# A change to a kernel

A Trainium2 kernel in raw Bass for eight cores. Each change is traced through the code before it is run; then its result is given, and at the end why.

## The inputs

From the reference program:

~~~python
kernel_name = 'mk_seq_postln_d1_jaxref_r8_d8bcbc'
_drawn_inputs = setup_inputs
def setup_inputs(seed: int=0):
    np.random.seed(seed)
    _w = jnp.asarray
    def _L0_attn_setup():
        import jax, jax.numpy as jnp
        import numpy as np
        NUM_HEADS = 16
        key = jax.random.key(seed)
        ks = jax.random.split(key, 5)
        B, S, D = (2, 256, 128)
        q = jax.random.normal(ks[0], (B, S, D), dtype=jnp.float32)
        k = jax.random.normal(ks[1], (B, S, D), dtype=jnp.float32)
        v = jax.random.normal(ks[2], (B, S, D), dtype=jnp.float32)
        in_w = jax.random.normal(ks[3], (3 * D, D), dtype=jnp.float32) * 0.02
        qkv_bias = jnp.zeros((3 * D,), dtype=jnp.float32)
        out_w = jax.random.normal(ks[4], (D, D), dtype=jnp.float32) * 0.02
        out_b = jnp.zeros((D,), dtype=jnp.float32)
        return {'q': q, 'k': k, 'v': v, 'in_w': in_w, 'qkv_bias': qkv_bias, 'out_w': out_w, 'out_b': out_b}
    _L0_attn_in = _L0_attn_setup()
    def _L0_ffn_setup():
        import jax, jax.numpy as jnp
        import numpy as np
        DIM = 128
        HIDDEN = 384
        SCALE = 1.0 / 127.0
        def _dequant(w_int, dtype):
            return w_int.astype(dtype) * jnp.asarray(SCALE, dtype)
        key = jax.random.key(seed)
        k_x, k_g, k_u, k_d = jax.random.split(key, 4)
        x = jax.random.normal(k_x, (4, 256, DIM), dtype=jnp.float32)
        w_gate = jax.random.randint(k_g, (HIDDEN, DIM), -127, 128, dtype=jnp.int32)
        w_up = jax.random.randint(k_u, (HIDDEN, DIM), -127, 128, dtype=jnp.int32)
        w_down = jax.random.randint(k_d, (DIM, HIDDEN), -127, 128, dtype=jnp.int32)
        return {'x': x, 'w_gate': w_gate, 'w_up': w_up, 'w_down': w_down}
    _L0_ffn_in = _L0_ffn_setup()
    _d = {'L0_attn_q': _L0_attn_in['q'], 'L0_attn_k': _L0_attn_in['k'], 'L0_attn_v': _L0_attn_in['v'], 'L0_attn_in_w': _L0_attn_in['in_w'], 'L0_attn_qkv_bias': _L0_attn_in['qkv_bias'], 'L0_attn_out_w': _L0_attn_in['out_w'], 'L0_attn_out_b': _L0_attn_in['out_b'], 'L0_ffn_w_gate': _L0_ffn_in['w_gate'], 'L0_ffn_w_up': _L0_ffn_in['w_up'], 'L0_ffn_w_down': _L0_ffn_in['w_down']}
    _x0 = _d['L0_attn_q']
    _d['L0_attn_q'] = jax.random.normal(jax.random.fold_in(jax.random.key(seed), 1), (8, 512, 128), dtype=_x0.dtype)
    del _x0
    return _d
def setup_inputs(seed=0):
    import zlib
    import numpy as np
    out = dict(_drawn_inputs(seed))
    spreads = {'L0_attn_qkv_bias': (0.0, 0.1), 'L0_attn_out_b': (0.0, 0.1)}
    factors = {'L0_attn_in_w': 8.0}
    for name, (base, spread) in spreads.items():
        noise = np.random.default_rng([zlib.crc32(name.encode()), seed]).standard_normal(out[name].shape)
        drawn = base * np.exp(spread * noise) if base else spread * noise
        out[name] = jnp.asarray(drawn.astype(out[name].dtype))
    for name, factor in factors.items():
        out[name] = (out[name] * factor).astype(out[name].dtype)
    return out
~~~

## The kernel

This version passes the check below.

~~~python
from contextlib import ExitStack
import numpy as np
import concourse.bass as bass
from concourse import mybir
from concourse.bass_utils import run_bass_kernel_spmd
ALU = mybir.AluOpType
ACT = mybir.ActivationFunctionType
AX = mybir.AxisListType
F32 = mybir.dt.float32
BF16 = mybir.dt.bfloat16
I32 = mybir.dt.int32
NCORES = 8
P = 128
S = 512
D = 128
H = 16
HD = D // H
HID = 384
C = HID // P
J = 4
G = H // J
HALVES = 2
HALF = S // HALVES
NT = HALF // P
KT = S // P
UNITS = HALVES * G
TILES = NT * J
PAIRS = H // 2
SLOTS = 8
SHIFT_SLOTS = 2
Q_PART, K_PART = (0, 0, 0, 1, 1, 2), (0, 1, 2, 0, 1, 0)
Q_SLOT, K_SLOT = (2, 5, 7), (2, 3, 4)
PARTS = 3
HEAD_ROWS = HD * SLOTS
SHIFT_ROWS = 2 * TILES
OROWS = 32
BANKS = 3
LEAD, GROWTH = 12, 4
DIRECT = 0, UNITS - 1
GATE_STEPS = ((UNITS - 2, 7), (UNITS - 1, 0), (UNITS - 1, 1))
TANH_STEPS = ((UNITS - 1, 1), (UNITS - 1, 2), (UNITS - 1, 4))
EPS = 1e-5
WEIGHT_SCALE = 1.0 / 127.0
SCORE_SCALE = 1.0 / float(HD) ** 0.5
TWO_ONES = float(np.uint32(0x3F803F80).view(np.float32))
WQ, WK, BIAS_Q, BIAS_K, ONES, FIRST = 0, P, 2 * P, 2 * P + 1, 2 * P + 2, 2 * P + 3
WV, WO, V_BIAS, IDENT, O_BIAS, LATER = 0, P, 2 * P, 3 * P, 4 * P, 4 * P + 1
def build_program():
    nc = bass.Bass("TRN2", target_bir_lowering=False)
    first_in = nc.dram_tensor("first_in", [P, FIRST], F32, kind="ExternalInput").ap()
    xT_in = nc.dram_tensor("xT_in", [P, S], F32, kind="ExternalInput").ap()
    later_in = nc.dram_tensor("later_in", [P, LATER], F32, kind="ExternalInput").ap()
    pick_in = nc.dram_tensor("pick_in", [P, 2, 2, PARTS, P], BF16, kind="ExternalInput").ap()
    ffn_in = nc.dram_tensor("ffn_in", [P, 3, HID], I32, kind="ExternalInput").ap()
    out = nc.dram_tensor("out", [S, D], F32, kind="ExternalOutput").ap()
    out_rows = out.rearrange("(h t p) d -> h p t d", h=HALVES, p=P)
    with ExitStack() as ctx:
        def sb(name, shape, dt=F32):
            return ctx.enter_context(nc.sbuf_tensor(name, shape, dt))
        def sem(name):
            return ctx.enter_context(nc.semaphore(name))
        first = sb("first", [P, FIRST])
        xT = sb("xT", [P, S])
        later = sb("later", [P, LATER])
        pick = sb("pick", [P, 2, 2, PARTS, P], BF16)
        w_int = sb("w_int", [P, 3, HID], I32)
        w_ffn = sb("w_ffn", [P, 3, HID])
        eps = sb("eps", [P, NT])
        minus_half = sb("minus_half", [P, NT])
        q_rest, k_rest = sb("q_rest", [P, S]), sb("k_rest", [P, S])
        q_parts, k_parts = sb("q_parts", [P, SLOTS, S], BF16), sb("k_parts", [P, SLOTS, S], BF16)
        q_stack = sb("q_stack", [P, HALVES, G, 2, HALF], BF16)
        k_stack = sb("k_stack", [P, PAIRS, S], BF16)
        warm = sb("warm", [P, S], BF16)
        primer = sb("primer", [P, 1])
        v_rows = sb("v_rows", [P, KT, P])
        v_ones = sb("v_ones", [P, G, KT, J, OROWS])
        neg_max = sb("neg_max", [P, 2, 2, TILES // 2])
        ident_bf = sb("ident_bf", [P, P], BF16)
        max_parts = sb("max_parts", [P, 2, 2, 2, TILES // 2], BF16)
        max_spread = sb("max_spread", [P, TILES // 2, P], BF16)
        shift_parts = sb("shift_parts", [SHIFT_ROWS, 2, P], BF16)
        probs = sb("probs", [P, 2, J, S])
        o_raw = sb("o_raw", [P, 2, HALF])
        recip = sb("recip", [P, 2, NT, J])
        o_rows = sb("o_rows", [P, HALVES, NT, P])
        oT = sb("oT", [P, HALVES, HALF])
        xT_biased = sb("xT_biased", [P, S])
        x1, result = (sb(name, [P, HALVES, NT, P]) for name in ("x1", "result"))
        norm1, norm2 = ([sb(f"{name}{k}", [P, HALVES, NT, *width]) for name, width in
                         (("stats", (6,)), ("mean_var", (2,)), ("var_eps", ()), ("rstd", ()))] for k in (1, 2))
        x1T = sb("x1T", [P, HALVES, HALF])
        tanh, gated = sb("tanh", [P, C, HALF]), sb("gated", [P, C, HALF])
        hidden = sb("hidden", [P, HALVES, C, HALF])
        ps_a = ctx.enter_context(nc.psum_tensor("ps_a", [P, BANKS, S], F32))
        ps_b = ctx.enter_context(nc.psum_tensor("ps_b", [P, BANKS, S], F32))
        ps_o = ctx.enter_context(nc.psum_tensor("ps_o", [P, S], F32))
        ps_m = ctx.enter_context(nc.psum_tensor("ps_m", [P, S], F32))
        first_loaded, xT_loaded, later_loaded = sem("first_loaded"), sem("xT_loaded"), sem("later_loaded")
        pick_loaded = sem("pick_loaded")
        ffn_loaded = sem("ffn_loaded")
        warm_set = sem("warm_set")
        slots_set, ones_set, const_set = sem("slots_set"), sem("ones_set"), sem("const_set")
        q_made, k_made, v_made = sem("q_made"), sem("k_made"), sem("v_made")
        q_first, k_first = sem("q_first"), sem("k_first")
        q_rested, k_rested = sem("q_rested"), sem("k_rested")
        q_second, k_second = sem("q_second"), sem("k_second")
        q_split, k_split = sem("q_split"), sem("k_split")
        q_late_split, q_late_repeated = sem("q_late_split"), sem("q_late_repeated")
        q_repeated, k_repeated = sem("q_repeated"), sem("k_repeated")
        q_picked, k_picked = sem("q_picked"), sem("k_picked")
        q_stacked, k_stacked = sem("q_stacked"), [sem(f"k_stacked{p}") for p in range(2)]
        q_filled = [[sem(f"q_filled{half}_{p}") for p in range(PAIRS)] for half in range(HALVES)]
        k_filled = [sem(f"k_filled{p}") for p in range(PAIRS)]
        shift_filled = [sem(f"shift_filled{u}") for u in range(UNITS)]
        v_kept, v_filled = sem("v_kept"), sem("v_filled")
        w_scaled, x_bias_added = sem("w_scaled"), sem("x_bias_added")
        a_scored, a_reduced = sem("a_scored"), sem("a_reduced")
        max_split, shift_turned, shift_kept = sem("max_split"), sem("shift_turned"), sem("shift_kept")
        ident_made, spread_set = sem("ident_made"), sem("spread_set")
        b_scored, exp_done, pv_done = sem("b_scored"), sem("exp_done"), sem("pv_done")
        o_kept, o_turned, recip_made, o_rows_made = sem("o_kept"), sem("o_turned"), sem("recip_made"), sem("o_rows_made")
        rows_turned, rows_kept, out_made = sem("rows_turned"), sem("rows_kept"), sem("out_made")
        stats1, stats2, mv1, mv2 = sem("stats1"), sem("stats2"), sem("mv1"), sem("mv2")
        var1, var2, rstd1, rstd2 = sem("var1"), sem("var2"), sem("rstd1"), sem("rstd2")
        x1_made, x1T_made, x1T_kept = sem("x1_made"), sem("x1T_made"), sem("x1T_kept")
        gate_made, up_made, tanh_done = sem("gate_made"), sem("up_made"), sem("tanh_done")
        gated_done, hidden_done, down_made = sem("gated_done"), sem("hidden_done"), sem("down_made")
        result_made, stored = sem("result_made"), sem("stored")
        ident = later[:, IDENT:IDENT + P]
        y1 = ((ps_a[:, 0, 0:P], ps_a[:, 1, 0:P]), (ps_m[:, 0:P], ps_o[:, 0:P]))
        y2 = ps_a[:, 0, 0:P], ps_a[:, 1, 0:P]
        up_banks = ps_o, ps_m, ps_a[:, 2, :]
        def place(u):
            return divmod(u, G)
        def head(g, j):
            return (J * g + j) // 2, j % 2
        def scored_by(m):
            return min(UNITS * TILES, LEAD + m + min(m, GROWTH))
        block = ctx.enter_context(nc.Block())
        @block.sync
        def _(sp):
            sp.dma_start(first[:, :], first_in).then_inc(first_loaded, 16)
            sp.dma_start(pick[:, :, :, :, :], pick_in).then_inc(pick_loaded, 16)
            sp.dma_start(later[:, :], later_in).then_inc(later_loaded, 16)
            sp.dma_start(w_int[:, :, :], ffn_in).then_inc(ffn_loaded, 16)
            def fill_q(half, p):
                sp.dma_start(q_stack[:, half, p // 2, p % 2, :],
                             q_parts[2 * HD * p:2 * HD * (p + 1), :, HALF * half:HALF * (half + 1)]
                             ).then_inc(q_filled[half][p], 16)
            def fill_k(p):
                sp.dma_start(k_stack[:, p, :], k_parts[2 * HD * p:2 * HD * (p + 1), :, :]).then_inc(k_filled[p], 16)
            def fill_shift(u):
                half, g = place(u)
                sp.wait_ge(shift_kept, u)
                for hh in range(2):
                    row = HEAD_ROWS * hh
                    sp.dma_start(q_stack[row:row + SHIFT_SLOTS, half, g, :, :].rearrange("c j s -> c (j s)"),
                                 shift_parts[TILES * hh:TILES * (hh + 1), u % 2, :]).then_inc(shift_filled[u], 16)
            sp.wait_ge(slots_set, 2)
            for p in range(2, PAIRS):
                if p == 2:
                    sp.wait_ge(k_repeated, 2)
                    sp.wait_ge(k_split, 2)
                fill_k(p)
                if p == 2:
                    sp.wait_ge(q_repeated, 2)
                    sp.wait_ge(q_split, 1)
                fill_q(0, p)
            fill_shift(1)
            sp.wait_ge(q_late_repeated, 2)
            sp.wait_ge(q_late_split, 1)
            for g in range(G):
                fill_q(1, 2 * g)
                fill_q(1, 2 * g + 1)
                fill_shift(g + 2)
            fill_shift(2 * G - 2)
            for half in range(HALVES):
                sp.wait_ge(result_made, half + 1)
                sp.dma_start(out_rows[half], result[:, half, :, :]).then_inc(stored, 16)
            sp.wait_ge(stored, 16 * HALVES)
        @block.tensor
        def _(pe):
            pe.wait_ge(warm_set, 1)
            def keep_warm_in(bank, count):
                for _ in range(count):
                    pe.matmul(bank, warm[:, 0:P], warm[:, :], start=True, stop=True)
            keep_warm_in(ps_a[:, 0, :], 8)
            pe.wait_ge(first_loaded, 16)
            pe.wait_ge(xT_loaded, 16)
            cols = [slice(HALF * n, HALF * (n + 1)) for n in range(2)]
            for n in range(2):
                pe.matmul(ps_b[:, n, 0:HALF], first[:, WK:WK + P], xT[:, cols[n]], start=True, stop=True
                          ).then_inc(k_made, 1)
            for n, bank in enumerate((ps_b[:, 2, :], ps_o)):
                pe.matmul(bank[:, 0:HALF], first[:, WQ:WQ + P], xT[:, cols[n]], start=True, stop=True
                          ).then_inc(q_made, 1)
            pe.wait_ge(pick_loaded, 16)
            for part, ready in enumerate((k_first, k_second, k_split)):
                pe.wait_ge(ready, 2)
                for p in range(2):
                    last = pe.matmul(ps_a[:, 2 * p, :], pick[:, 1, p, part, :], k_parts[:, K_SLOT[part], :],
                                     start=(part == 0), stop=(part == PARTS - 1))
            last.then_inc(k_picked, 1)
            for ready in (q_first, q_second, q_split):
                pe.wait_ge(ready, 1)
            for p in range(2):
                for part in range(PARTS):
                    last = pe.matmul(ps_a[:, 1, cols[p]], pick[:, 0, p, part, :],
                                     q_parts[:, Q_SLOT[part], cols[0]],
                                     start=(part == 0), stop=(part == PARTS - 1))
            last.then_inc(q_picked, 1)
            pe.wait_ge(later_loaded, 16)
            for t in range(KT):
                last = pe.matmul(ps_m[:, t * P:(t + 1) * P], xT[:, t * P:(t + 1) * P], later[:, WV:WV + P],
                                 start=True, stop=True)
            last.then_inc(v_made, 1)
            def score_a(n):
                u, a = divmod(n, TILES)
                (half, g), (t, j) = place(u), divmod(a, J)
                p, hh = head(g, j)
                rows = slice(HEAD_ROWS * hh, HEAD_ROWS * (hh + 1))
                if n < BANKS:
                    pe.wait_ge(k_stacked[p], 1)
                    pe.wait_ge(q_stacked, 1)
                elif u > 0 and t == 0 and j % 2 == 0:
                    pe.wait_ge(q_filled[half][p], 16)
                    if half == 0:
                        pe.wait_ge(k_filled[p], 16)
                if n >= BANKS:
                    pe.wait_ge(a_reduced, n - BANKS + 1)
                pe.matmul(ps_a[:, n % BANKS, :], q_stack[rows, half, g, j // 2, P * t:P * (t + 1)],
                          k_stack[rows, p, :], start=True, stop=True).then_inc(a_scored, 1)
            def score_b(m):
                u, b = divmod(m, TILES)
                (half, g), (kp, j) = place(u), divmod(b, J)
                p, hh = head(g, j)
                rows = slice(HEAD_ROWS * hh, HEAD_ROWS * (hh + 1))
                if b == 0:
                    pe.wait_ge(shift_filled[u], 2 if u in DIRECT else 32)
                if m >= BANKS:
                    pe.wait_ge(exp_done, m - BANKS + 1)
                else:
                    pe.wait_ge(*((k_rested, 1), (k_rested, 2), (q_rested, 1))[m])
                for i in range(2):
                    k0 = P * (2 * kp + i)
                    last = pe.matmul(ps_b[:, m % BANKS, HALF * i:HALF * (i + 1)], k_stack[rows, p, k0:k0 + P],
                                     q_stack[rows, half, g, j // 2, :], start=True, stop=True)
                last.then_inc(b_scored, 1)
            def weigh_values(u, kt):
                half, g = place(u)
                kp, i = divmod(kt, 2)
                if i == 0:
                    pe.wait_ge(exp_done, TILES * u + J * (kp + 1))
                if kt == 0:
                    pe.wait_ge(v_filled, g + 1)
                    if u == 0:
                        pe.wait_ge(q_rested, 2)
                    else:
                        pe.wait_ge(o_kept, u)
                for j in range(J):
                    last = pe.matmul(ps_o[OROWS * j:OROWS * (j + 1), 0:HALF], v_ones[:, g, kt, j, :],
                                     probs[:, kp, j, HALF * i:HALF * (i + 1)], start=(kt == 0), stop=(kt == KT - 1))
                if i == 1:
                    last.then_inc(pv_done, 1)
            def turn_shift(u, free):
                pe.wait_ge(max_split, 2 * u + 2)
                pe.wait_ge(*free)
                if u in DIRECT:
                    for n in range(TILES // 2):
                        last = pe.matmul(ps_m[:, P * n:P * (n + 1)], max_spread[:, n, :], ident_bf[:, :],
                                         start=True, stop=True)
                else:
                    last = pe.matmul(ps_m[0:SHIFT_ROWS, 0:P], max_parts[:, u % 2, :, :, :]
                                     .rearrange("p h c n -> p (h c n)"), ident_bf[:, :], start=True, stop=True)
                last.then_inc(shift_turned, 1)
            def turn_outputs(u, free):
                pe.wait_ge(o_kept, u + 1)
                pe.wait_ge(*free)
                for t in range(NT):
                    last = pe.transpose(ps_m[:, t * P:(t + 1) * P], o_raw[:, u % 2, t * P:(t + 1) * P], ident)
                last.then_inc(o_turned, 1)
            def turn_rows(half, bank, free):
                pe.wait_ge(o_rows_made, G * (half + 1))
                pe.wait_ge(*free)
                for t in range(NT):
                    last = pe.transpose(bank[:, t * P:(t + 1) * P], o_rows[:, half, t, :], ident)
                last.then_inc(rows_turned, 1)
            def residual_in(half, *free):
                pe.wait_ge(x_bias_added, 1)
                for banks_free in free:
                    pe.wait_ge(*banks_free)
                for t in range(NT):
                    at = HALF * half + P * t
                    pe.matmul(y1[half][t], xT_biased[:, at:at + P], ident, start=True, stop=False)
            def project_out(half):
                pe.wait_ge(rows_kept, half + 1)
                for t in range(NT):
                    last = pe.matmul(y1[half][t], oT[:, half, t * P:(t + 1) * P],
                                     later[:, WO:WO + P], start=False, stop=True)
                last.then_inc(out_made, 1)
            def turn_x1(half, bank, free):
                pe.wait_ge(x1_made, half + 1)
                pe.wait_ge(*free)
                for t in range(NT):
                    last = pe.transpose(bank[:, t * P:(t + 1) * P], x1[:, half, t, :], ident)
                last.then_inc(x1T_made, 1)
            def gate(half, c, to):
                pe.wait_ge(x1T_kept, half + 1)
                pe.wait_ge(w_scaled, 3)
                pe.matmul(to, w_ffn[:, 0, c * P:(c + 1) * P], x1T[:, half, :], start=True, stop=True
                          ).then_inc(gate_made, 1)
            def up(half, c, to):
                pe.matmul(to, w_ffn[:, 1, c * P:(c + 1) * P], x1T[:, half, :], start=True, stop=True
                          ).then_inc(up_made, 1)
            def x1_in(half, free):
                pe.wait_ge(*free)
                for t in range(NT):
                    pe.matmul(y2[t], x1T[:, half, t * P:(t + 1) * P], ident, start=True, stop=False)
            def down(half, c):
                pe.wait_ge(hidden_done, C * half + c + 1)
                for t in range(NT):
                    last = pe.matmul(y2[t], hidden[:, half, c, t * P:(t + 1) * P],
                                     w_ffn[:, 2, c * P:(c + 1) * P], start=False, stop=(c == C - 1))
                if c == C - 1:
                    last.then_inc(down_made, 1)
            for n in range(LEAD):
                score_a(n)
                if n == 0:
                    pe.wait_ge(q_rested, 1)
                if n < LEAD - 1:
                    keep_warm_in(ps_b[:, BANKS - 1, :], 1 if n else 2)
            pe.wait_ge(ident_made, 1)
            turn_shift(0, (v_kept, 1))
            for m in range(UNITS * TILES):
                u, s = divmod(m, TILES)
                score_b(m)
                for n in range(scored_by(m), scored_by(m + 1)):
                    score_a(n)
                if s == 2 and u >= 1:
                    for kt in (2, 3):
                        weigh_values(u - 1, kt)
                if s == 2 and u < UNITS - 1:
                    turn_shift(u + 1, (o_rows_made, u - 1) if u >= 2 else (shift_kept, 1) if u else (shift_filled[0], 2))
                if (u, s) == (G + 1, 3):
                    turn_rows(0, ps_m, (shift_kept, u + 1))
                if s == 6:
                    for kt in (0, 1):
                        weigh_values(u, kt)
                if s == 6 and u >= 1:
                    turn_outputs(u - 1, (rows_kept, 1) if u == G + 1 else (shift_kept, u + 1)
                                 if u < G + 1 else (shift_filled[UNITS - 1], 2) if u == G + 2 else (o_rows_made, u - 1))
                if (u, s) == (G + 1, 7):
                    residual_in(0, (a_reduced, UNITS * TILES))
                    project_out(0)
                if (u, s) == (G + 2, 5):
                    turn_x1(0, ps_a[:, 2, :], (a_reduced, UNITS * TILES))
                if (u, s) in GATE_STEPS:
                    c = GATE_STEPS.index((u, s))
                    gate(0, c, ps_a[:, c, 0:HALF])
                    up(0, c, ps_a[:, c, HALF:2 * HALF])
            pe.wait_ge(hidden_done, C)
            keep_warm_in(ps_a[:, 2, :], 2)
            for kt in (2, 3):
                weigh_values(UNITS - 1, kt)
            keep_warm_in(ps_a[:, 2, :], 3)
            turn_outputs(UNITS - 1, (o_rows_made, UNITS - 1))
            x1_in(0, (hidden_done, C))
            for c in range(C - 1):
                down(0, c)
            turn_rows(1, ps_a[:, 2, :], (hidden_done, C))
            residual_in(1, (o_rows_made, UNITS), (o_kept, UNITS))
            project_out(1)
            down(0, C - 1)
            pe.wait_ge(exp_done, UNITS * TILES)
            keep_warm_in(ps_b[:, 0, :], 13)
            turn_x1(1, ps_a[:, 2, :], (rows_kept, 2))
            keep_warm_in(ps_b[:, 0, :], 2)
            for c in range(C):
                gate(1, c, ps_b[:, c, 0:HALF])
            for c in range(C):
                up(1, c, up_banks[c][:, 0:HALF])
            x1_in(1, (result_made, 1))
            for c in range(C):
                down(1, c)
        @block.scalar
        def _(act):
            act.dma_start(xT[:, :], xT_in).then_inc(xT_loaded, 16)
            act.wait_ge(warm_set, 1)
            act.activation(primer[:, :], warm[:, 0:1], ACT.Exp)
            def first_part(made, n, dst, bank, bias, done):
                act.wait_ge(made, n + 1)
                act.activation(dst, bank[:, 0:HALF], ACT.Identity, bias=bias).then_inc(done, 1)
            def second_part(rested, n, dst, src, done):
                act.wait_ge(rested, n + 1)
                act.copy(dst, src).then_inc(done, 1)
            cols = [slice(HALF * n, HALF * (n + 1)) for n in range(2)]
            bias_q, bias_k = first[:, BIAS_Q:BIAS_Q + 1], first[:, BIAS_K:BIAS_K + 1]
            for n in range(2):
                first_part(k_made, n, k_parts[:, K_SLOT[0], cols[n]], ps_b[:, n, :], bias_k, k_first)
            first_part(q_made, 0, q_parts[:, Q_SLOT[0], cols[0]], ps_b[:, 2, :], bias_q, q_first)
            for n in range(2):
                second_part(k_rested, n, k_parts[:, K_SLOT[1], cols[n]], k_rest[:, cols[n]], k_second)
            second_part(q_rested, 0, q_parts[:, Q_SLOT[1], cols[0]], q_rest[:, cols[0]], q_second)
            first_part(q_made, 1, q_parts[:, Q_SLOT[0], cols[1]], ps_o, bias_q, q_first)
            act.wait_ge(k_picked, 1)
            act.activation(k_stack[:, 0, :], ps_a[:, 0, :], ACT.Identity, bias=first[:, ONES:ONES + 1]
                           ).then_inc(k_stacked[0], 1)
            act.wait_ge(q_picked, 1)
            act.copy(q_stack[:, 0, 0, :, :].rearrange("p j s -> p (j s)"), ps_a[:, 1, :]).then_inc(q_stacked, 1)
            act.wait_ge(v_made, 1)
            act.copy(v_rows[:, :, :].rearrange("p t n -> p (t n)"), ps_m[:, :]).then_inc(v_kept, 1)
            second_part(q_rested, 1, q_parts[:, Q_SLOT[1], cols[1]], q_rest[:, cols[1]], q_second)
            act.copy(q_parts[:, 3:5, cols[1]], q_parts[:, 2:3, cols[1]].to_broadcast([P, 2, HALF])
                     ).then_inc(q_late_repeated, 1)
            act.wait_ge(q_second, 2)
            act.copy(q_parts[:, 6, cols[1]], q_parts[:, 5, cols[1]]).then_inc(q_late_repeated, 1)
            act.wait_ge(ffn_loaded, 16)
            for w, scale in enumerate((WEIGHT_SCALE, WEIGHT_SCALE, 0.5 * WEIGHT_SCALE)):
                act.mul(w_ffn[:, w, :], w_int[:, w, :], scale).then_inc(w_scaled, 1)
            def exponential(m):
                u, b = divmod(m, TILES)
                kp, j = divmod(b, J)
                act.wait_ge(b_scored, m + 1)
                if u >= 1:
                    act.wait_ge(pv_done, 2 * (u - 1) + kp + 1)
                act.activation(probs[:, kp, j, :], ps_b[:, m % BANKS, :], ACT.Exp, scale=SCORE_SCALE
                               ).then_inc(exp_done, 1)
            def keep_shift_rows(u, hh):
                half, g = place(u)
                row = HEAD_ROWS * hh
                act.wait_ge(shift_turned, u + 1)
                act.copy(q_stack[row:row + SHIFT_SLOTS, half, g, :, :].rearrange("c j s -> c (j s)"),
                         ps_m[row:row + SHIFT_SLOTS, :]).then_inc(shift_filled[u], 1)
            def keep_outputs(u):
                act.wait_ge(pv_done, 2 * u + 2)
                if u >= 2:
                    act.wait_ge(o_turned, u - 1)
                act.copy(o_raw[:, u % 2, :], ps_o[:, 0:HALF]).then_inc(o_kept, 1)
            def keep_rows(half, bank):
                act.wait_ge(rows_turned, half + 1)
                act.copy(oT[:, half, :], bank[:, 0:HALF]).then_inc(rows_kept, 1)
            def keep_x1T(half, bank):
                act.wait_ge(x1T_made, half + 1)
                act.copy(x1T[:, half, :], bank[:, 0:HALF]).then_inc(x1T_kept, 1)
            def gate_tanh(half, c, bank):
                n = C * half + c
                act.wait_ge(*((gate_made, n + 1) if half else (up_made, n + 1)))
                if half:
                    act.wait_ge(gated_done, c + 1)
                act.activation(tanh[:, c, :], bank[:, 0:HALF], ACT.Tanh, scale=0.5).then_inc(tanh_done, 1)
            keep_shift_rows(0, 0)
            keep_shift_rows(0, 1)
            for m in range(UNITS * TILES):
                u, s = divmod(m, TILES)
                exponential(m)
                if (u, s) == (UNITS - 2, 3):
                    keep_shift_rows(UNITS - 1, 0)
                if s == 3 and u >= 1:
                    keep_outputs(u - 1)
                if (u, s) == (G + 1, 3):
                    keep_rows(0, ps_m)
                if (u, s) == (G + 2, 5):
                    keep_x1T(0, ps_a[:, 2, :])
                if (u, s) in TANH_STEPS:
                    c = TANH_STEPS.index((u, s))
                    gate_tanh(0, c, ps_a[:, c, :])
            def deviation(norm, mv_done, done):
                _, mean_var, std, _ = norm
                act.wait_ge(mv_done, 2)
                act.activation(std[:, 1, :], mean_var[:, 1, :, 1], ACT.Sqrt, bias=eps[:, 0:1]).then_inc(done, 1)
            keep_outputs(UNITS - 1)
            act.wait_ge(const_set, 2)
            act.activation(primer[:, :], eps[:, 0:1], ACT.Sqrt)
            keep_rows(1, ps_a[:, 2, :])
            deviation(norm1, mv1, var1)
            act.activation(primer[:, :], eps[:, 0:1], ACT.Tanh)
            keep_x1T(1, ps_a[:, 2, :])
            for c in range(C):
                gate_tanh(1, c, ps_b[:, c, :])
            act.activation(primer[:, :], eps[:, 0:1], ACT.Sqrt)
            deviation(norm2, mv2, var2)
        @block.vector
        def _(dve):
            dve.memset(warm[:, :].bitcast(F32), 0.0).then_inc(warm_set, 1)
            for parts, word in ((q_parts, 0.0), (k_parts, TWO_ONES)):
                dve.memset(parts[:, 0:SHIFT_SLOTS, :].rearrange("p c s -> p (c s)").bitcast(F32), word
                           ).then_inc(slots_set, 1)
            cols = [slice(HALF * n, HALF * (n + 1)) for n in range(2)]
            bias_q, bias_k = first[:, BIAS_Q:BIAS_Q + 1], first[:, BIAS_K:BIAS_K + 1]
            def rest(part_made, n, rest_of, bank, bias, parts, done):
                dve.wait_ge(part_made, n + 1)
                dve.scalar_tensor_tensor(out=rest_of[:, cols[n]], in0=bank[:, 0:HALF], scalar=bias,
                                         in1=parts[:, 2, cols[n]], op0=ALU.add, op1=ALU.subtract).then_inc(done, 1)
            def third_part(rested, second_made, n, rest_of, second, third, done):
                dve.wait_ge(rested, n + 1)
                dve.wait_ge(second_made, n + 1)
                dve.tensor_tensor(third[:, cols[n]], rest_of[:, cols[n]], second[:, cols[n]], ALU.subtract
                                  ).then_inc(done, 1)
            def repeat(parts, to, part, columns, done):
                dve.tensor_copy(parts[:, to, columns], parts[:, part:part + 1, columns]
                                .to_broadcast(parts[:, to, columns].shape)).then_inc(done, 1)
            for n in range(2):
                rest(k_first, n, k_rest, ps_b[:, n, :], bias_k, k_parts, k_rested)
            rest(q_first, 0, q_rest, ps_b[:, 2, :], bias_q, q_parts, q_rested)
            for n in range(2):
                third_part(k_rested, k_second, n, k_rest, k_parts[:, K_SLOT[1], :], k_parts[:, K_SLOT[2], :], k_split)
            third_part(q_rested, q_second, 0, q_rest, q_parts[:, Q_SLOT[1], :], q_parts[:, Q_SLOT[2], :], q_split)
            repeat(k_parts, slice(5, 8, 2), 2, slice(0, S), k_repeated)
            repeat(k_parts, slice(6, 7), 3, slice(0, S), k_repeated)
            dve.wait_ge(k_picked, 1)
            dve.tensor_scalar(k_stack[:, 1, :], ps_a[:, 2, :], first[:, ONES:ONES + 1], None, ALU.add
                              ).then_inc(k_stacked[1], 1)
            repeat(q_parts, slice(3, 5), 2, cols[0], q_repeated)
            repeat(q_parts, slice(6, 7), 5, cols[0], q_repeated)
            def maxima(n):
                u, a = divmod(n, TILES)
                t, j = divmod(a, J)
                dve.wait_ge(a_scored, n + 1)
                at = NT * (j // 2) + t
                dve.tensor_reduce(neg_max[:, u % 2, j % 2, at:at + 1], ps_a[:, n % BANKS, :], AX.X, ALU.max,
                                  negate=True).then_inc(a_reduced, 1)
            def keep_shift(u):
                dve.wait_ge(shift_turned, u + 1)
                if u >= 3:
                    dve.wait_ge(shift_filled[u - 2], 32)
                dve.tensor_copy(shift_parts[:, u % 2, :], ps_m[0:SHIFT_ROWS, 0:P]).then_inc(shift_kept, 1)
            def keep_shift_rows(u, hh):
                half, g = place(u)
                row = HEAD_ROWS * hh
                dve.wait_ge(shift_turned, u + 1)
                dve.tensor_copy(q_stack[row:row + SHIFT_SLOTS, half, g, :, :].rearrange("c j s -> c (j s)"),
                                ps_m[row:row + SHIFT_SLOTS, :]).then_inc(shift_filled[u], 1)
            def sums_inverse(u):
                dve.wait_ge(o_turned, u + 1)
                turned = ps_m[:, 0:HALF].rearrange("p (t j r) -> p t j r", t=NT, j=J)
                dve.reciprocal(recip[:, u % 2, :, :], turned[:, :, :, HD]).then_inc(recip_made, 1)
            def finish_heads(u):
                half, g = place(u)
                turned = ps_m[:, 0:HALF].rearrange("p (t j r) -> p t j r", t=NT, j=J)
                dve.wait_ge(recip_made, u + 1)
                dve.tensor_tensor(o_rows[:, half, :, J * HD * g:J * HD * (g + 1)]
                                  .rearrange("p t (j d) -> p t j d", j=J), turned[:, :, :, 0:HD],
                                  recip[:, u % 2, :, :].rearrange("p t (j o) -> p t j o", o=1)
                                  .to_broadcast([P, NT, J, HD]), ALU.mult).then_inc(o_rows_made, 1)
            def statistics(half, made, y, norm, stats_done, mv_done):
                stats, mean_var = norm[:2]
                dve.wait_ge(made, half + 1)
                for t in range(NT):
                    dve.bn_stats(stats[:, half, t, :], y[t]).then_inc(stats_done, 1)
                for t in range(NT):
                    dve.wait_ge(stats_done, NT * half + t + 1)
                    last = dve.bn_aggr(mean_var[:, half, t, :], stats[:, half, t, :])
                last.then_inc(mv_done, 1)
            def inverse(norm, var_ready, done):
                _, _, std, rstd = norm
                dve.wait_ge(var_ready, 2)
                dve.reciprocal(rstd[:, 1, :], std[:, 1, :]).then_inc(done, 1)
            def normalize(half, dst, y, norm, rstd_ready, done):
                _, mean_var, _, rstd = norm
                dve.wait_ge(rstd_ready, half + 1)
                for t in range(NT):
                    last = dve.tensor_scalar(dst[:, half, t, :], y[t], mean_var[:, half, t, 0:1],
                                             rstd[:, half, t:t + 1], ALU.subtract, ALU.mult)
                last.then_inc(done, 1)
            def gate_product(half, c, gates):
                dve.wait_ge(tanh_done, C * half + c + 1)
                dve.scalar_tensor_tensor(out=gated[:, c, :], in0=tanh[:, c, :], scalar=1.0,
                                         in1=gates, op0=ALU.add, op1=ALU.mult).then_inc(gated_done, 1)
            def hidden_product(half, c, ups):
                n = C * half + c
                dve.wait_ge(gated_done, n + 1)
                dve.wait_ge(up_made, n + 1)
                dve.tensor_tensor(hidden[:, half, c, :], gated[:, c, :], ups, ALU.mult).then_inc(hidden_done, 1)
            def statistics_1(half):
                statistics(half, out_made, y1[half], norm1, stats1, mv1)
            def statistics_2(half):
                statistics(half, down_made, y2, norm2, stats2, mv2)
            for n in range(LEAD):
                maxima(n)
                if n == 0:
                    rest(q_first, 1, q_rest, ps_o, bias_q, q_parts, q_rested)
            for m in range(UNITS * TILES):
                u, s = divmod(m, TILES)
                for n in range(scored_by(m), scored_by(m + 1)):
                    maxima(n)
                if s == 7 and u >= 1:
                    sums_inverse(u - 1)
                    finish_heads(u - 1)
                if s == 3 and u < UNITS - 2:
                    keep_shift(u + 1)
                if s == 3 and u == UNITS - 2:
                    keep_shift_rows(UNITS - 1, 1)
                if (u, s) == (G + 1, 7):
                    statistics_1(0)
                if (u, s) == (G + 2, 2):
                    normalize(0, x1, y1[0], norm1, rstd1, x1_made)
                if (u, s) in TANH_STEPS:
                    c = TANH_STEPS.index((u, s))
                    gate_product(0, c, ps_a[:, c, 0:HALF])
                    hidden_product(0, c, ps_a[:, c, HALF:2 * HALF])
            sums_inverse(UNITS - 1)
            finish_heads(UNITS - 1)
            statistics_1(1)
            statistics_2(0)
            inverse(norm1, var1, rstd1)
            normalize(1, x1, y1[1], norm1, rstd1, x1_made)
            normalize(0, result, y2, norm2, rstd2, result_made)
            for c in range(C):
                gate_product(1, c, ps_b[:, c, 0:HALF])
            for c in range(C):
                hidden_product(1, c, up_banks[c][:, 0:HALF])
            statistics_2(1)
            inverse(norm2, var2, rstd2)
            normalize(1, result, y2, norm2, rstd2, result_made)
        @block.gpsimd
        def _(pool):
            pool.memset(v_ones[:, :, :, :, :], 1.0).then_inc(ones_set, 1)
            pool.memset(minus_half[:, :], -0.5).then_inc(const_set, 1)
            pool.memset(eps[:, :], EPS).then_inc(const_set, 1)
            pool.memset(max_spread[:, :, :].rearrange("p n r -> p (n r)").bitcast(F32), 0.0).then_inc(spread_set, 1)
            pool.wait_ge(q_rested, 2)
            pool.wait_ge(q_second, 2)
            pool.tensor_tensor(q_parts[:, Q_SLOT[2], HALF:2 * HALF], q_rest[:, HALF:2 * HALF], q_parts[:, Q_SLOT[1], HALF:2 * HALF],
                               ALU.subtract).then_inc(q_late_split, 1)
            pool.wait_ge(later_loaded, 16)
            pool.tensor_copy(ident_bf[:, :], ident).then_inc(ident_made, 1)
            pool.wait_ge(v_kept, 1)
            pool.wait_ge(ones_set, 1)
            for g in range(G):
                cols = slice(J * HD * g, J * HD * (g + 1))
                bias = later[:, V_BIAS:V_BIAS + P][:, cols].rearrange("p (o j d) -> p o j d", o=1, j=J)
                pool.tensor_tensor(v_ones[:, g, :, :, 0:HD], v_rows[:, :, cols].rearrange("p t (j d) -> p t j d", j=J),
                                   bias.to_broadcast([P, KT, J, HD]), ALU.add).then_inc(v_filled, 1)
            pool.wait_ge(xT_loaded, 16)
            pool.tensor_scalar(xT_biased[:, :], xT[:, :], later[:, O_BIAS:O_BIAS + 1], 1.0, ALU.add, ALU.mult
                               ).then_inc(x_bias_added, 1)
            def split_maxima(u):
                if u in DIRECT:
                    spread = max_spread[:, :, :].rearrange("p n (h r) -> p h n r", h=2)
                    high, low = spread[:, :, :, 0], spread[:, :, :, 1]
                else:
                    high, low = max_parts[:, u % 2, :, 0, :], max_parts[:, u % 2, :, 1, :]
                pool.wait_ge(a_reduced, TILES * (u + 1))
                if u >= 2:
                    pool.wait_ge(shift_turned, u - 1)
                pool.tensor_copy(high, neg_max[:, u % 2, :, :]).then_inc(max_split, 1)
                pool.wait_ge(max_split, 2 * u + 1)
                pool.tensor_tensor(low, neg_max[:, u % 2, :, :], high, ALU.subtract).then_inc(max_split, 1)
            def inverse_deviation(half, norm, mv_done, var_ready, ready):
                _, mean_var, var_eps, rstd = norm
                pool.wait_ge(mv_done, half + 1)
                pool.tensor_tensor(var_eps[:, half, :], mean_var[:, half, :, 1], eps[:, :], ALU.add
                                   ).then_inc(var_ready, 1)
                pool.wait_ge(var_ready, half + 1)
                pool.tensor_tensor(rstd[:, half, :], var_eps[:, half, :], minus_half[:, :], ALU.pow
                                   ).then_inc(ready, 1)
            pool.wait_ge(const_set, 2)
            pool.wait_ge(spread_set, 1)
            for u in range(UNITS):
                split_maxima(u)
            inverse_deviation(0, norm1, mv1, var1, rstd1)
            inverse_deviation(0, norm2, mv2, var2, rstd2)
    return nc
def kernel(L0_attn_q, L0_attn_k, L0_attn_v, L0_attn_in_w, L0_attn_qkv_bias, L0_attn_out_w, L0_attn_out_b,
           L0_ffn_w_gate, L0_ffn_w_up, L0_ffn_w_down):
    x = np.asarray(L0_attn_q)
    in_w, qkv_bias = np.asarray(L0_attn_in_w), np.asarray(L0_attn_qkv_bias)
    ones = np.zeros((2, HD, SLOTS), np.float32)
    ones[:, :, 0:SHIFT_SLOTS] = 1.0
    pick = np.zeros((H, HD, 2, 2, PARTS, 2, HD, SLOTS), mybir.dt.np(BF16))
    for p in range(2):
        for hh in range(2):
            for d in range(HD):
                for slot in range(SLOTS - SHIFT_SLOTS):
                    for w, part in enumerate((Q_PART[slot], K_PART[slot])):
                        pick[2 * p + hh, d, w, p, part, hh, d, SHIFT_SLOTS + slot] = 1.0
    first = np.concatenate([in_w[0:D].T, in_w[D:2 * D].T, qkv_bias[0:D, None], qkv_bias[D:2 * D, None],
                            ones.reshape(P, 1)], axis=1)
    later = np.concatenate([
        in_w[2 * D:].T, np.asarray(L0_attn_out_w).T, np.broadcast_to(qkv_bias[2 * D:], (P, D)),
        np.eye(P, dtype=np.float32), np.asarray(L0_attn_out_b)[:, None]], axis=1)
    w_down = np.asarray(L0_ffn_w_down).T.reshape(C, P, D).transpose(1, 0, 2).reshape(P, HID)
    ffn = np.stack([np.asarray(L0_ffn_w_gate).T, np.asarray(L0_ffn_w_up).T, w_down], axis=1)
    shared = {"first_in": np.ascontiguousarray(first), "later_in": np.ascontiguousarray(later),
              "ffn_in": np.ascontiguousarray(ffn), "pick_in": pick.reshape(P, 2, 2, PARTS, P)}
    in_maps = [{**shared, "xT_in": np.ascontiguousarray(x[c].T)} for c in range(NCORES)]
    res = run_bass_kernel_spmd(build_program(), in_maps, core_ids=list(range(NCORES)))
    return np.stack([res.results[c]["out"] for c in range(NCORES)])
~~~

## The check

Each version is built for the chip and then run in the instruction-level simulator with its race detector on. The run must end, and the outputs must be finite and agree with the reference within bounds. A version can fail by a data race, a semaphore race, a deadlock, NaN or inf, wrong values, a read of memory that it has not written, or a refusal by the build. The simulator fills memory that was never written with NaN and refuses most reads of bytes that still belong to an earlier tile. The race detector takes semaphore waits and drains, with what follows from them, as order. Queue order serves between TensorE's matmuls and transposes, except in the row-tile case below; on another engine it does not order a compute instruction's write after an earlier compute instruction's read, whatever the distance. It also counts as data races, when nothing orders them, two engines on one PSUM bank and 32-partition quadrant, reads included; two matmuls from different row tiles of one tiling mode into one bank and quadrant; and two Pool instructions in which different Q7 cores both read or both write the same 16 partitions, the cores being counted from each operand's start partition. A wait on an engine's compute instruction covers its earlier compute instructions. Most reads of SBUF or PSUM bytes last written under another tensor's name are refused, padding included.

## Change 1, to the kernel above

~~~diff
--- before.py
+++ after.py
@@ -35,7 +35,7 @@
 SHIFT_ROWS = 2 * TILES
 OROWS = 32
 BANKS = 3
-LEAD, GROWTH = 12, 4
+LEAD, GROWTH = 11, 5
 DIRECT = 0, UNITS - 1
 GATE_STEPS = ((UNITS - 2, 7), (UNITS - 1, 0), (UNITS - 1, 1))
 TANH_STEPS = ((UNITS - 1, 1), (UNITS - 1, 2), (UNITS - 1, 4))
~~~

### Trace

1. The diff has one hunk. `LEAD, GROWTH = 12, 4` becomes `11, 5`. The names feed `scored_by`, the tensor loop `for n in range(LEAD)` with its `if n < LEAD - 1` warm-up matmuls in `ps_b` bank 2, and the vector loop `for n in range(LEAD)` of `maxima`. No shape, buffer or semaphore is added.

2. Schedule values, with `UNITS * TILES` = 8 * 8 = 64. Old `scored_by(0..5)`: 12, 14, 16, 18, 20, 21. New: 11, 13, 15, 17, 19, 21. From m = 5 both give 16 + m, capped at 64. Does any n go missing or repeat? The lead covers 0..10, and m = 0 covers 11, 12; m = 1: 13, 14; m = 2: 15, 16; m = 3: 17, 18; m = 4: 19, 20; m = 5: 21. At m = 47, n = 63 closes the list. The tensor and vector queues both call the same function, so every n occurs once on each.

3. Can the lead block? `score_a(10)` has u = 1, t = 0, j = 2, p = 3, bank 1. It waits for `q_filled[0][3]`, `k_filled[3]` at 16 and `a_reduced` at 8. Those fills stand in the sync queue before `fill_shift(1)`, and need only the split and repeat semaphores, which come from work ahead of the vector lead loop. `score_a(11)`, now after `score_b(0)`, is t = 0, j = 3, p = 3 and has no fill wait of its own; the wait made at n = 10 on the same queue covers it.

4. Does unit 0's shift still arrive? `turn_shift(0, ...)` waits for `max_split` 2, behind `a_reduced` 8. Eleven maxima are issued before it is needed, so 8 is reached. Then `score_b(0)` waits `shift_filled[0]` 2, both increments made by the scalar engine's two `keep_shift_rows(0, hh)`. Nothing there asks for a score beyond n = 7.

5. The tight place is m = 2. The tensor engine issues `score_b(2)`, `score_a(15)`, `score_a(16)`, then `turn_shift(1)`, which waits for `max_split` 4, hence `a_reduced` 16, that is maxima 0..15. Is n = 15 issued by then? `scored_by(3)` = 17, so yes, with one to spare where there were two. The vector queue at m = 2 runs maxima 15 and 16 with no wait on `shift_turned` ahead of them. At m = 3 it runs maxima 17, 18 and then `keep_shift(1)`; scores 17 and 18 follow `turn_shift(1)` on the tensor queue and need `a_reduced` 15 and 16. No cycle forms.

6. Unit 2 at n = 16 waits for `q_filled[0][4]` and `k_filled[4]`. The sync queue issues all p = 2..7 before it stops in `fill_shift(1)` on `shift_kept` 1. So the fills needed before `turn_shift(1)` do not depend on it.

7. Is `neg_max` overwritten too early? Unit 2 reuses parity 0 from `maxima(16)`, which waits `a_scored` 17. That score now comes at m = 2, after the tensor wait on `max_split` 2 in `turn_shift(0)`, so Pool's reads of unit 0 are ordered before it. Unit 3 begins at n = 24, issued at m = 8 in both versions, after the `max_split` 4 wait at m = 2. The write after read is closed.

8. PSUM banks. `score_a(n)` waits `a_reduced` n - 2 for bank n % 3, independent of the step it is issued in. The warm-up matmuls in `ps_b` bank 2 become one fewer (n = 0..9). The first still follows `q_rested` 1, and that vector read follows `q_first`, the scalar read. `score_b(2)` writes the same bank on the same queue, with 64-row operands; does a row-tile clash arise? Head 0 and head 1 rows begin at 0 and 64, but unit 0's `score_b(2)` is j = 2, row start 0, and the last warm-up now lies before `score_a(10)`, `turn_shift(0)` and `score_b(0)`, whose `shift_filled[0]` wait follows `max_split` 2. The warm matmul spans every row of the array, in another tiling mode than the 64-row score, and before the change it stood in the same position relative to `turn_shift(0)`. The concern of two row tiles of one mode does not describe this pair, and queue order serves it.

9. Adjacent `score_a` pairs write different banks; each bank's reuse passes the vector reduction. Later events, such as `residual_in(0, (a_reduced, 64))` at m = 47 after n = 63, lie where the schedules coincide.

10. The riskiest new placement is `turn_shift(1)` with one score of margin; `scored_by(3)` = 17 against 16 needed closes it. Values are unchanged, since only issue order of independent scores moves. The forecast is a pass.

Verdict before the run: it passes the check (chance of passing: 95 in 100).

### Result

The version passed the check.

## Why change 1 passed

A near version deadlocked:

~~~text
DeadlockException: Deadlock detected!
simulate(): machine quiescent with 5 timeline(s) still parked — deadlock:
  Core 0: DVE waits for PE, PE waits for DVE.
  Core 0: DVE is stuck at I-1296 (EventSemaphore, just before kernel.py:550): out_made (Sem181) is 0 and must be >= 1. PE I-619 (Matmult, kernel.py:299) would add 1, but comes 5 instructions after I-614, where PE is stuck; 1 more instruction would add to it.
  Core 0: PE is stuck at I-614 (EventSemaphore, just before kernel.py:295): a_reduced (Sem166) is 63 and must be >= 64. DVE I-1304 (TensorReduce, kernel.py:521) would add 1, but comes 8 instructions after I-1296, where DVE is stuck.
[cut]
~~~

From that version to this one:

~~~diff
--- before.py
+++ after.py
@@ -36,5 +36,5 @@
 OROWS = 32
 BANKS = 3
-LEAD, GROWTH = 12, 3
+LEAD, GROWTH = 11, 5
 DIRECT = 0, UNITS - 1
 GATE_STEPS = ((UNITS - 2, 7), (UNITS - 1, 0), (UNITS - 1, 1))
~~~

The tightest place is m = 47, where (u, s) == (G + 1, 7). The tensor queue runs `residual_in(0, (a_reduced, UNITS * TILES))`, which needs all 64 maxima. On the vector queue `statistics_1(0)` waits there for `out_made`, which only the following `project_out(0)` gives. So score 63 must be issued on the tensor queue, and maximum 63 on the vector queue, by m = 47.

Both queues take their range from `return min(UNITS * TILES, LEAD + m + min(m, GROWTH))`. With `LEAD, GROWTH = 11, 5`, `scored_by(47)` = 63 and `scored_by(48)` = 64, so n = 63 falls in m = 47, ahead of both waits, with none to spare.

The near version's 12, 3 gives `scored_by(48)` = 63. Score and maximum 63 slip to m = 48, behind the waits. Its message shows that cycle: PE stuck with `a_reduced` 63 of 64, DVE stuck with `out_made` 0, the missing TensorReduce 8 instructions behind the stuck DVE wait. The rule comes from the code: LEAD + GROWTH must be at least 16 here.

The early steps hold too. `turn_shift(1)` at m = 2 needs 16 maxima, and `scored_by(3)` is 17. Bank reuse follows `pe.wait_ge(a_reduced, n - BANKS + 1)`, whatever step a score is issued in.

On a chip. No chip run of this version is shown, and a pass in the simulator leaves that open.

The trace in hindsight. The forecast was right. Step 2, with `scored_by` equal to 16 + m from m = 5 and n = 63 at m = 47, decided it, and step 9 tied this to `residual_in`. Step 3 is false where it says the fills "need only the split and repeat semaphores": the sync queue also waits for `slots_set` 2, which the vector engine's memsets give before its lead loop, so the conclusion stands. Step 10 names `turn_shift(1)`, with one score to spare, as the riskiest new placement; that count is right, while the wait at m = 47 has none to spare and is unchanged from the kernel before. The pass settles the cycle question of step 5 and the tiling question of step 8 for the checker only.

To carry over. When the constants of a run-ahead schedule change, compute the last item's step as well as the first ones, and compare it with every wait that needs the full count, on both queues that share the schedule.
